# A change to a kernel

A Trainium2 kernel in raw Bass. Each change is traced through the code before it is run; then its result is given, and at the end why.

## The inputs

From the reference program:

~~~python
kernel_name = 'mk_audio_tower_d1_tok_audfeat256_r4_e2315c'
~~~

The reference program's inputs, by name, type and shape:

~~~text
x: float32 [32, 375, 64]
L0_tok_score_proj: float32 [64, 1]
L0_attn_qkv_w: float32 [192, 64]
L0_attn_qkv_b: float32 [192]
L0_attn_proj_w: float32 [64, 64]
L0_attn_proj_b: float32 [64]
L0_attn_logit_scale: float32 [8]
L0_attn_mlp1_w: float32 [96, 2]
L0_attn_mlp1_b: float32 [96]
L0_attn_mlp2_w: float32 [8, 96]
L0_attn_mlp2_b: float32 [8]
L0_ffn_gamma: float32 [64]
L0_ffn_beta: float32 [64]
L0_ffn_Wr: float32 [64, 8]
L0_ffn_br: float32 [8]
L0_ffn_W1: float32 [8, 64, 128]
L0_ffn_b1: float32 [8, 128]
L0_ffn_W2: float32 [8, 128, 64]
L0_ffn_b2: float32 [8, 64]
~~~

## The kernel

This version passes the check below. Parts that the changes do not touch are left out, as marked.

~~~python
import concourse.bass as bass
from concourse import mybir
from contextlib import ExitStack
B, N, C = 32, 375, 64
NSEL = N // 2
H, D = 8, 8
E, HID = 8, 128
META = 96
HALF = (NSEL + 1) // 2
LQ = 2 * HALF
REST = NSEL - HALF
TP, TC = 125, 3
REL = LQ + NSEL - 1
KSCALE = 16.0
WSCALE = 64.0
QW = 32
NCH, CB = 8, 4
CT = 2 * CB
EPS = 1e-5
MAGIC = float(0x5F3759DF)
class Batch:
    def __init__(self, pair, rest):
        self.pair, self.rest = pair, rest
    def __add__(self, d):
        return Batch(self.pair, self.rest + d)
    @property
    def n(self):
        return 2 * self.pair + self.rest
    @property
    def buf(self):
        return self.rest % 2
    @property
    def turn(self):
        return self.pair + self.rest // 2
    def within(self, count):
        return not isinstance(self.pair, int) or 0 <= self.n < count
def passed(eng, sem, value):
    if not isinstance(value, int) or value > 0:
        eng.wait_ge(sem, value)
def held(eng, sem, value, spare):
    passed(eng, sem, value)
    eng.sem_inc(spare, 1)
def audio_tower(nc, x, score_proj, qkv_w, qkv_b, proj_w, proj_b, logit_scale, mlp1_w, mlp1_b,
                mlp2_w, mlp2_b, gamma, beta, Wr, br, W1, b1, W2, b2, rel_log, out):
    f32, f16, i32 = mybir.dt.float32, mybir.dt.float16, mybir.dt.int32
    ALU, ACT, AX = mybir.AluOpType, mybir.ActivationFunctionType, mybir.AxisListType
    bias_dram = nc.dram_tensor("bias_scratch", (3, H, HALF, REL), f16, kind="Internal").ap()
    ctx = ExitStack()
    with ctx:
        def sb(name, shape, dt=f32):
            return ctx.enter_context(nc.sbuf_tensor(name, shape, dt))
        def ps(name, banks):
            return ctx.enter_context(nc.psum_tensor(name, [128, 512 * banks], f32))
        def sem(name):
            return ctx.enter_context(nc.semaphore(name))
        ident = sb("ident", [128, 128])
        ident16 = sb("ident16", [128, 128], f16)
        before = sb("before", [TP, TC, N])
# ... lines 59 to 62 left out
        w_qkv = sb("w_qkv", [C + 1, 3 * C])
        w_proj = sb("w_proj", [C + 1, C])
        w_raw = sb("w_raw", [META, 2, C])
        wp_raw = sb("wp_raw", [C, C])
        qk_scale = sb("qk_scale", [HALF, 2, 2, H])
        ls = sb("ls", [HALF, H])
        rel = sb("rel", [2, 2 * REL])
        m1t = sb("m1t", [2, META])
        m1b = sb("m1b", [META, 1])
        m2t = sb("m2t", [META, H])
        m2rep = sb("m2rep", [META, H, 128])
        m2b = sb("m2b", [128, H])
        m2bs = sb("m2bs", [128, H])
        hid = sb("hid", [META, 2 * REL])
        hT = sb("hT", [HID, 2, E, CT * HALF])
        hT_flat = hT[0:HALF, :, :, :].rearrange("p b e n -> p (b e n)")
        dist = hT_flat[:, 0:H * REL].rearrange("p (h w) -> p h w", h=H)
        dist16 = hT_flat[:, H * REL:H * REL + 3 * H * REL // 2].bitcast(f16).rearrange("p (r h w) -> p r h w", r=3, h=H)
        bias_q = sb("bias_q", [128, 2, H, NSEL], f16)
        bias_k = sb("bias_k", [128, 2, 2, H, LQ], f16)
        X = sb("X", [TP, 2, TC, C + 1])
# ... lines 84 to 106 left out
        V = sb("V", [128, 2, 2, H, QW])
        P = sb("P", [128, 4, 4, LQ])
# ... lines 109 to 155 left out
        s1 = ps("s1", 2)
        s2 = ps("s2", 4)
        MA = ps("MA", 1)
        MB = ps("MB", 1)
        MA16 = MA[:, :].bitcast(f16)
        MC = s2[:, 1024:1536]
# ... lines 162 to 171 left out
        S = {n: sem(n) for n in names}
# ... lines 173 to 179 left out
         out_done1) = [S[n] for n in names]
        x_loaded = [sem("x_loaded0"), sem("x_loaded1")]
        spare = sem("spare")
        out_done = [out_done0, out_done1]
        x_v = x.rearrange("b (p c) f -> b p c f", c=TC)
        FIRST, LAST = 2, B - 6
        def steps(eng, step, after=()):
            for t in range(-5, FIRST):
                step(Batch(0, t))
            with eng.Fori(FIRST // 2, LAST // 2) as k:
                step(Batch(k, 0))
                step(Batch(k, 1))
            for t in range(LAST, B + 1):
                step(Batch(0, t))
                for at, first_chunk in after:
                    if t == at:
                        first_chunk(Batch(0, 0))
        def chunk_steps(eng, step):
            for c in range(-1, 2):
                step(Batch(0, c))
            with eng.Fori(1, (NCH - 2) // 2) as k:
                step(Batch(k, 0))
                step(Batch(k, 1))
            for c in range(NCH - 2, NCH):
                step(Batch(0, c))
        block = ctx.enter_context(nc.Block())
        @block.sync
        def _(sp):
            def load_x(b):
                passed(sp, gathered, b.n - 1)
                sp.dma_start(X[:, b.buf, :, 0:C], x_v[b.n, :, :, :]).then_inc(x_loaded[b.buf], 16)
            sp.dma_start(wscore[:, :], score_proj.rearrange("f o -> o f").broadcast_to([TP, C])).then_inc(c_wscore, 16)
            load_x(Batch(0, 0))
            load_x(Batch(0, 1))
            load_x(Batch(0, 2))
            for tile in range(2):
                for part in range(2):
                    src = bass.AP(bias_dram.tensor, bias_dram.offset + part * H * HALF * REL + NSEL - 1 - HALF * tile,
                                  [[REL - 1, HALF - tile], [HALF * REL, H], [1, LQ]])
                    if tile == 0 and part == 0:
                        sp.wait_ge(const_pool, 11)
                        sp.wait_ge(bias_stored, 16)
                    sp.dma_start(bias_k[0:HALF - tile, tile, part, :, :], src).then_inc(bias_loaded, 16)
                src = bass.AP(bias_dram.tensor, bias_dram.offset + 2 * H * HALF * REL + NSEL - HALF * tile,
                              [[REL - 1, HALF], [HALF * REL, H], [1, NSEL]])
                sp.dma_start(bias_q[0:HALF, tile, :, :], src).then_inc(bias_loaded, 16)
                if tile == 0:
                    load_x(Batch(0, 3))
            with sp.Fori(2, B // 2) as k:
                load_x(Batch(k, 0))
                load_x(Batch(k, 1))
            def store(c):
                if not c.within(NCH):
                    return
                sp.wait_ge(y_out, CT * (c.n + 1))
                for half, rows in ((0, HALF), (1, REST)):
                    dst = out[bass.ds(c.n * CB, CB), half * HALF:half * HALF + rows, :].rearrange("b p f -> p b f")
                    src = yo[0:rows, c.buf, :, :].rearrange("p (b t) f -> p b t f", t=2)[:, :, half, :]
                    sp.dma_start(dst, src).then_inc(out_done[c.buf], 16)
            chunk_steps(sp, store)
            sp.wait_ge(out_done[0], 16 * NCH)
            sp.wait_ge(out_done[1], 16 * NCH)
        @block.gpsimd
        def _(pool):
            nc.gpsimd.memset(ident[:, :], 0.0).then_inc(const_pool, 1)
            nc.gpsimd.memset(tiny[:, :], -1e-37).then_inc(const_pool, 1)
            nc.gpsimd.iota(place_i[:, :], pattern=[[1, LQ]], base=0, channel_multiplier=0).then_inc(const_pool, 1)
            nc.gpsimd.iota(prio_i[:, :], pattern=[[-1, E]], base=E, channel_multiplier=0).then_inc(const_pool, 1)
            pool.wait_ge(const_pool, 4)
            nc.gpsimd.affine_select(out=ident[:, :], in_=ident[:, :], compare_op=ALU.not_equal, fill=1.0,
                                    base=0, pattern=[[-1, 128]], channel_multiplier=1).then_inc(const_pool, 1)
            for c in range(TC):
                nc.gpsimd.affine_select(out=before[:, c, :], in_=tiny[:, :], compare_op=ALU.is_gt, fill=0.0,
                                        base=c, pattern=[[-1, TC], [-3, TP]],
                                        channel_multiplier=TC).then_inc(const_pool, 1)
            for n, pad in enumerate((bias_q[64:128, :, :, :], bias_k[64:128, :, :, :, :], P[64:128, :, :, :])):
                pool.wait_ge(const_pool, 8 + n)
                nc.gpsimd.memset(pad, 0.0).then_inc(const_pool, 1)
            def newton(sems, count, base, y, v, t):
                for r in range(3):
                    nc.gpsimd.tensor_tensor(t, y, y, ALU.mult).then_inc(sems, 1)
                    pool.wait_ge(sems, base + 4 * r + 1)
                    nc.gpsimd.tensor_tensor(t, t, v, ALU.mult).then_inc(sems, 1)
                    held(pool, sems, base + 4 * r + 2, spare)
                    nc.gpsimd.tensor_scalar(t, t, -0.5, 1.5, ALU.mult, ALU.add).then_inc(sems, 1)
                    pool.wait_ge(sems, base + 4 * r + 3)
                    nc.gpsimd.tensor_tensor(y, y, t, ALU.mult).then_inc(sems, 1)
                    if r < 2 or count > 12:
                        pool.wait_ge(sems, base + 4 * r + 4)
            def step(t):
                b = t + 1
                if b.within(B):
                    pool.wait_ge(qkv_out, 2 * (b.n + 1))
                    held(pool, pv_done, 4 * (b.n - 1), spare)
                    for tile in range(2):
                        nc.gpsimd.tensor_copy(V[0:HALF, b.buf, tile, :, 0:D],
                                              qkv[:, b.buf, tile, 2 * C:3 * C].rearrange("p (h d) -> p h d", d=D)
                                              ).then_inc(v_done, 1)
                b = t + 2
                if b.within(B):
                    held(pool, t2_ready, b.n - 1, spare)
                    nc.gpsimd.memset(stack[:, b.buf, :, 0, :, 24:25].rearrange("p t h o -> p t (h o)"),
                                     0.0).then_inc(max_clear, 1)
                b = t + 5
                if b.within(B):
                    pool.wait_ge(rank_done, TC * (b.n + 1))
                    held(pool, gathered, b.n - 1, spare)
                    for c in range(TC):
                        nc.gpsimd.tensor_scalar(onehot[:, b.buf, c, :], place[:, :], rank[:, b.buf, c:c + 1],
                                                None, ALU.is_equal).then_inc(onehot_done, 1)
                turn = t + 4
                if turn.within(B + 1):
                    pool.wait_ge(norm_steps, 5 * (turn.n + 1))
                    newton(newton_done, 13, 13 * turn.n, ny[:, :], nv[:, :], nt[:, :])
                    passed(pool, stack_dve, 3 * turn.n - 5)
                    nc.gpsimd.tensor_tensor(qk_factor[:, :], ny[:, 0:4 * H],
                                            qk_scale[:, :, :, :].rearrange("p t q h -> p (t q h)"),
                                            ALU.mult).then_inc(newton_done, 1)
            pool.wait_ge(const_pool, 11)
            pool.wait_ge(const_dve, 4)
            pool.wait_ge(const_act, 7)
            steps(pool, step)
            def rows(v):
                return v.rearrange("p (o f) -> p o f", o=1).broadcast_to([HALF, CT, C])
            def affine(b):
                if not b.within(NCH):
                    return
                at = 15 * b.n
                pool.wait_ge(n_stat, 19 * (b.n + 1))
                newton(n_pool, 12, at, n_y[:, :], n_v[:, :], n_t[:, :])
                pool.wait_ge(n_normed, CT * (b.n + 1))
                nc.gpsimd.tensor_tensor(n_z[:, :, :], n_z[:, :, :], rows(gam[:, :]), ALU.mult).then_inc(n_pool, 1)
                pool.wait_ge(n_pool, at + 13)
                nc.gpsimd.tensor_tensor(n_x[:, :, :], n_z[:, :, :], rows(bet[:, :]), ALU.add).then_inc(n_pool, 1)
                pool.wait_ge(n_hi, b.n + 1)
                nc.gpsimd.tensor_tensor(xs[:, :, C:2 * C], n_x[:, :, :], xs[:, :, 0:C],
                                        ALU.subtract).then_inc(n_pool, 1)
            affine(Batch(0, 0))
            chunk_steps(pool, lambda c: affine(c + 2))
        @block.scalar
        def _(act):
            act.dma_start(rel[:, :], rel_log).then_inc(c_rel, 16)
            act.dma_start(m1t[:, :], mlp1_w.rearrange("m c -> c m"), allow_slow_non_contiguous=True).then_inc(c_mlp, 16)
            act.dma_start(m1b[:, :], mlp1_b.rearrange("(m o) -> m o", o=1)).then_inc(c_mlp, 16)
            act.dma_start(m2t[:, :], mlp2_w.rearrange("h m -> m h"), allow_slow_non_contiguous=True).then_inc(c_mlp, 16)
            act.dma_start(m2b[:, :], mlp2_b.rearrange("(o n) -> o n", o=1).broadcast_to([128, H])).then_inc(c_mlp, 16)
            for half in range(2):
                act.dma_start(w_raw[:, half, :], qkv_w[half * META:(half + 1) * META, :]).then_inc(c_qkvw, 16)
            act.dma_start(w_qkv[C:C + 1, :], qkv_b.rearrange("(o n) -> o n", o=1)).then_inc(c_qkvb, 16)
            act.dma_start(wp_raw[:, :], proj_w).then_inc(c_projw, 16)
            act.dma_start(w_proj[C:C + 1, :], proj_b.rearrange("(o n) -> o n", o=1)).then_inc(c_projb, 16)
            act.dma_start(ls[:, :], logit_scale.rearrange("(o n) -> o n", o=1).broadcast_to([HALF, H])).then_inc(c_ls, 16)
            act.wait_ge(c_mlp, 64)
            for r in range(2):
                act.wait_ge(const_pe, r + 1)
                nc.scalar.activation(hid[:, r * REL:(r + 1) * REL], s1[0:META, 512 * r:512 * r + REL], ACT.Relu,
                                     bias=m1b[:, :]).then_inc(const_act, 1)
            act.wait_ge(const_pe, 5)
            nc.scalar.activation(w_qkv[0:C, 0:META], MA[0:C, 0:META], ACT.Copy).then_inc(const_act, 1)
            nc.scalar.activation(w_qkv[0:C, META:2 * META], MA[0:C, META:2 * META], ACT.Copy).then_inc(const_act, 1)
            nc.scalar.activation(w_proj[0:C, :], MA[0:C, 192:192 + C], ACT.Copy).then_inc(const_act, 1)
            act.wait_ge(const_dve, 3)
            for half in range(2):
                nc.scalar.activation(qk_scale[:, half, 0, :], ls[:, :], ACT.Exp).then_inc(const_act, 1)
            act.wait_ge(const_dve, 4)
            for n in range(2 * H):
                r, h = n // H, n % H
                act.wait_ge(const_pe, 6 + n)
                nc.scalar.activation(dist[:, h, :] if r == 0 else dist16[:, 2, h, :], s2[0:HALF, 512 * (n % 4):512 * (n % 4) + REL], ACT.Identity,
                                     bias=m2bs[0:HALF, h:h + 1], scale=KSCALE).then_inc(const_act, 1)
            act.wait_ge(const_dve, CONST_DVE)
            act.wait_ge(const_act, CONST_ACT)
            act.dma_start(bias_dram.rearrange("r h p w -> p (r h) w"),
                          dist16.rearrange("p r h w -> p (r h) w")).then_inc(bias_stored, 16)
            def load_experts():
                act.dma_start(w1raw[0:C, :, :], W1.rearrange("e d h -> d e h")).then_inc(c_moe, 16)
                act.dma_start(w1raw[C:2 * C, :, :], W1.rearrange("e d h -> d e h")).then_inc(c_moe, 16)
                act.dma_start(wr_raw[0:C, :], Wr).then_inc(c_moe, 16)
                act.dma_start(wr_raw[C:2 * C, :], Wr).then_inc(c_moe, 16)
                act.dma_start(w2[:, :, :], W2.rearrange("e h d -> h e d")).then_inc(c_moe, 16)
                act.dma_start(b1raw[:, :], b1).then_inc(c_moe, 16)
                for row in range(2):
                    act.dma_start(b2raw[row:row + 1, :], b2.rearrange("(o e) d -> o (e d)", o=1)).then_inc(c_moe, 16)
                act.dma_start(br_b[:, :], br.rearrange("(o n) -> o n", o=1).broadcast_to([HALF, E])).then_inc(c_moe, 16)
                act.dma_start(gam[:, :], gamma.rearrange("(o n) -> o n", o=1).broadcast_to([HALF, C])).then_inc(c_moe, 16)
                act.dma_start(bet[:, :], beta.rearrange("(o n) -> o n", o=1).broadcast_to([HALF, C])).then_inc(c_moe, 16)
            def exps(b, pair):
                if not b.within(B):
                    return
                rows = HALF - pair % 2
                if isinstance(b.pair, int) and b.n == 0 and pair == 0:
                    act.wait_ge(const_pool, 11)
                passed(act, pv_done, 4 * (b.n - 1) + pair + 1)
                for k in range(2):
                    act.wait_ge(s2_ready, 8 * b.n + 2 * pair + k + 1)
                    nc.scalar.activation(P[0:rows, pair, 2 * k:2 * k + 2, :].rearrange("p j l -> p (j l)"),
                                         s2[0:rows, 512 * k:512 * k + 2 * LQ], ACT.Exp,
                                         scale=1.0 / KSCALE).then_inc(exp_done, 1)
            def step(t):
                if isinstance(t.pair, int) and t.n == -1:
                    load_experts()
                b = t + (-1)
                if b.within(B):
                    act.wait_ge(pv_done, 4 * (b.n + 1))
                    passed(act, to_ready, b.n)
                    nc.scalar.activation(oT[:, :, :], MB[:, 0:2 * LQ].rearrange("p (g l) -> p g l", g=2),
                                         ACT.Copy).then_inc(oT_out, 1)
                b = t
                if b.within(B):
# ... lines 389 to 413 left out
                if b.within(B):
# ... lines 415 to 417 left out
                    pv = MC[0:HALF, 0:6 * C].rearrange("p (t f) -> p t f", t=2)
                    nc.scalar.activation(qkv[:, b.buf, :, :], pv, ACT.Copy).then_inc(qkv_out, 1)
                    passed(act, norm_steps, 5 * b.n + 1)
                    nc.scalar.activation(sq[:, :, :], pv[:, :, 0:2 * C], ACT.Square).then_inc(qkv_out, 1)
                exps(t, 2)
                b = t + 2
                if b.within(B):
                    act.wait_ge(stack_dve, 3 * b.n + 1)
                    passed(act, t2_ready, b.n - 1)
                    nc.scalar.activation(stack[:, b.buf, :, :, :, 0:D].rearrange("p t q h d -> p (t q h) d"),
                                         qn[:, :, :].rearrange("p t (g d) -> p (t g) d", d=D),
                                         ACT.Copy).then_inc(stack_hi, 1)
                    for qk, at in ((0, D), (1, 2 * D)):
                        nc.scalar.activation(stack[:, b.buf, :, qk, :, at:at + D],
                                             qn[:, :, qk * C:(qk + 1) * C].rearrange("p t (h d) -> p t h d", d=D),
                                             ACT.Copy).then_inc(stack_hi, 1)
                exps(t, 3)
                b = t + 2
                if b.within(B):
                    act.wait_ge(t1_ready, b.n + 1)
                    passed(act, s1_ready, 8 * (b.n - 1))
                    nc.scalar.activation(qT1[:, b.buf, :, :], t1_view[:, 0, :, :],
                                         ACT.Copy).then_inc(t1_out, 1)
                    passed(act, s2_ready, 8 * (b.n - 1))
                    for hh in range(4):
                        q = slice(32 * hh, 32 * hh + 32)
                        nc.scalar.activation(kT[q, b.buf, :, hh, :],
                                             t1_view[q, 1, :, :],
                                             ACT.Copy).then_inc(t1_out, 1)
            def round_normed(b):
                act.wait_ge(n_pool, 15 * b.n + 14)
                passed(act, xsT_ready, b.n)
                nc.scalar.activation(xs[:, :, 0:C], n_x[:, :, :], ACT.Copy).then_inc(n_hi, 1)
            def copy_normed(b):
                act.wait_ge(xsT_ready, b.n + 1)
                passed(act, h_ready, E * (b.n - 1))
                passed(act, lg_ready, b.n - 1)
                nc.scalar.activation(xsT[:, b.buf, :], MA16[:, 0:CT * HALF], ACT.Copy).then_inc(xsT_out, 1)
            steps(act, step, after=((B - 1, round_normed), (B, copy_normed)))
            act.wait_ge(const_pe, 22)
            nc.scalar.activation(b1c[:, :], MB[:, 0:E], ACT.Copy).then_inc(const_act, 1)
            act.wait_ge(const_act, CONST_ACT + 1)
            def chunk(c):
                b = c + 2
                layer = c + 1
                for e in range(E):
                    if layer.within(NCH):
                        act.wait_ge(h_ready, E * layer.n + e + 1)
# ... lines 466 to 468 left out
                        nc.scalar.activation(hT[:, layer.buf, e, :].rearrange("p (k c) -> p k c", k=2), hv, ACT.Gelu,
                                             bias=b1c[:, e:e + 1], scale=1.0 / WSCALE).then_inc(gelu_done, 1)
                    if e == 4 and b.within(NCH):
                        round_normed(b)
                    if e == 6 and b.within(NCH):
                        copy_normed(b)
                if layer.within(NCH):
                    act.wait_ge(gates, 16 * layer.n + 13)
                    nc.scalar.activation(th[:, :], dif[:, :], ACT.Tanh, scale=0.5).then_inc(th_done, 1)
            chunk_steps(act, chunk)
        @block.vector
        def _(dve):
# ... lines 481 to 488 left out
            nc.vector.memset(V[:, :, :, :, :], 0.0)
            nc.vector.memset(stack[:, :, :, :, :, :], 0.0).then_inc(const_dve, 1)
            dve.wait_ge(const_pool, 8)
            nc.vector.tensor_copy(ident16[:, :], ident[:, :])
            nc.vector.tensor_copy(place[:, :], place_i[:, :])
            nc.vector.tensor_copy(prio[:, :], prio_i[:, :])
            dve.wait_ge(const_dve, 1)
            nc.vector.memset(stack[:, :, :, 1, :, 24:25].rearrange("p b t h o -> p (b t) (h o)"), 1.0)
            nc.vector.memset(V[0:HALF, :, :, :, D:D + 1].rearrange("p b t h o -> p (b t) (h o)"), 1.0).then_inc(const_dve, 1)
            dve.wait_ge(c_ls, 16)
            nc.vector.tensor_scalar(ls[:, :], ls[:, :], LOG100, None, ALU.min).then_inc(const_dve, 1)
            dve.wait_ge(c_mlp, 64)
            nc.vector.tensor_scalar(m2bs[:, :], m2b[:, :], KSCALE, None, ALU.mult)
            nc.vector.tensor_copy(m2rep[:, :, :], m2t[:, :].rearrange("p (h o) -> p h o", o=1)
                                  .broadcast_to([META, H, 128])).then_inc(const_dve, 1)
            for h in range(H):
                dve.wait_ge(const_act, 8 + h)
                nc.vector.tensor_copy(dist16[:, 0, h, :], dist[:, h, :]).then_inc(const_dve, 1)
                dve.wait_ge(const_dve, 5 + 2 * h)
                nc.vector.tensor_tensor(dist16[:, 1, h, :], dist[:, h, :], dist16[:, 0, h, :],
                                        ALU.subtract).then_inc(const_dve, 1)
            def prepare_experts():
                dve.wait_ge(c_moe, 176)
                nc.vector.tensor_scalar(w1raw[:, :, :], w1raw[:, :, :], WSCALE, None, ALU.mult)
                nc.vector.tensor_scalar(wr_raw[:, :], wr_raw[:, :], WSCALE, None, ALU.mult).then_inc(const_dve, 1)
                dve.wait_ge(const_dve, CONST_DVE + 1)
                nc.vector.tensor_copy(w1s[:, :, 0, :], w1raw[:, :, :])
                nc.vector.tensor_copy(wrs[:, 0, :], wr_raw[:, :])
                nc.vector.tensor_copy(b2hl[:, 0, :], b2raw[:, :]).then_inc(const_dve, 1)
                dve.wait_ge(const_dve, CONST_DVE + 2)
                nc.vector.tensor_tensor(w1s[:, :, 1, :], w1raw[:, :, :], w1s[:, :, 0, :], ALU.subtract)
                nc.vector.tensor_tensor(wrs[:, 1, :], wr_raw[:, :], wrs[:, 0, :], ALU.subtract)
                nc.vector.tensor_tensor(b2hl[:, 1, :], b2raw[:, :], b2hl[:, 0, :], ALU.subtract).then_inc(const_dve, 1)
                dve.wait_ge(const_dve, CONST_DVE + 3)
                nc.vector.tensor_scalar(b2rows[0:2, :], b2hl[:, 1, :], ident[0:2, 1:2], None, ALU.mult).then_inc(const_dve, 1)
                dve.wait_ge(const_dve, CONST_DVE + 4)
                nc.vector.scalar_tensor_tensor(b2rows[0:2, :], b2hl[:, 0, :], ident[0:2, 0:1], b2rows[0:2, :], ALU.mult,
                                               ALU.add).then_inc(const_dve, 1)
            def split_max(b, n):
                if not b.within(B):
                    return
                half, j = n // 4, n % 4
                dve.wait_ge(s1_ready, 8 * b.n + n + 1)
                nc.vector.tensor_reduce(stack[:, b.buf, half, 0, 2 * j:2 * j + 2, 24:25],
                                        s1[0:HALF, 512 * (n % 2):512 * (n % 2) + 2 * NSEL].rearrange("p (h m) -> p h m", h=2),
                                        AX.X, ALU.max, negate=True).then_inc(neg_max, 1)
            def step(t):
                if isinstance(t.pair, int) and t.n == 0:
                    prepare_experts()
                squares = sq[:, :, :].rearrange("p t (g d) -> p (t g) d", d=D)
                scored, gated, turn, normed, last = t + 5, t + 4, t + 3, t + 2, t + (-1)
                if (t + 5).within(B):
# ... lines 541 to 543 left out
                    nc.vector.tensor_tensor(prod[:, :, :], X[:, b.buf, :, 0:C],
                                            wscore[:, :].rearrange("p (o f) -> p o f", o=1).broadcast_to([TP, TC, C]),
                                            ALU.mult).then_inc(score, 1)
                if (t + 5).within(B):
                    b = t + 5
# ... lines 549 to 630 left out
                if normed.within(B):
                    b = normed
                    dve.wait_ge(stack_hi, 3 * b.n + 1)
                    for qk, at in ((0, 2 * D), (1, D)):
                        nc.vector.tensor_tensor(stack[:, b.buf, :, qk, :, at:at + D],
                                                qn[:, :, qk * C:(qk + 1) * C].rearrange("p t (h d) -> p t h d", d=D),
                                                stack[:, b.buf, :, qk, :, 0:D], ALU.subtract).then_inc(stack_dve, 1)
                if (t + 4).within(B + 1):
                    dve.wait_ge(norm_steps, p + 4)
# ... lines 640 to 645 left out
                split_max(t + 1, 7)
            def statistics(b):
                if isinstance(b.pair, int):
                    dve.wait_ge(h_done, CB * (b.n + 1))
                src = hsel[:, bass.ds(b.n * CB, CB), :, :].rearrange("p b t f -> p (b t) f")
                for j in range(CT):
                    nc.vector.bn_stats(n_stats[:, j, :], src[:, j, :]).then_inc(n_stat, 1)
                held(dve, n_stat, 19 * b.n + 8, spare)
                for j in range(CT):
                    nc.vector.bn_aggr(n_mv[:, j, :], n_stats[:, j, :]).then_inc(n_stat, 1)
                dve.wait_ge(n_stat, 19 * b.n + 16)
                nc.vector.tensor_scalar(n_v[:, :], n_mv[:, :, 1], 1.0 + EPS, EPS * EPS, ALU.mult, ALU.add).then_inc(n_stat, 1)
                dve.wait_ge(n_stat, 19 * b.n + 17)
                nc.vector.tensor_scalar(n_i[:, :], n_v[:, :].bitcast(i32), 1, None,
                                        ALU.logical_shift_right).then_inc(n_stat, 1)
                dve.wait_ge(n_stat, 19 * b.n + 18)
                nc.vector.tensor_scalar(n_y[:, :].bitcast(i32), n_i[:, :], -1.0, MAGIC, ALU.mult,
                                        ALU.add).then_inc(n_stat, 1)
            def normed(b):
                dve.wait_ge(n_pool, 15 * b.n + 12)
                for j in range(CT):
                    hb = hsel[:, bass.ds(b.n * CB + j // 2, 1), j % 2, :].rearrange("p o f -> p (o f)")
                    nc.vector.tensor_scalar(n_z[:, j, :], hb, n_mv[:, j, 0:1], n_y[:, j:j + 1], ALU.subtract,
                                            ALU.mult).then_inc(n_normed, 1)
            dve.wait_ge(c_wscore, 16)
            steps(dve, step, after=((B - 2, statistics), (B - 1, normed)))
            dve.wait_ge(h_done, B)
            def weight(c, j):
                if not c.within(NCH):
                    return
                if j == 0:
                    dve.wait_ge(gates, 16 * (c.n + 1))
                dve.wait_ge(y_ready, CT * c.n + j + 1)
                passed(dve, y_sum, CT * c.n + j - 1)
                nc.vector.tensor_tensor(yw[:, j % 2, :, :],
                                        s1[0:HALF, 512 * (j % 2):512 * (j % 2) + 512].rearrange("p (e d) -> p e d", e=E),
                                        wfull[:, c.buf, j, :].rearrange("p (e o) -> p e o", o=1).broadcast_to([HALF, E, C]),
                                        ALU.mult).then_inc(y_read, 1)
            def total(c, j):
                if not c.within(NCH):
                    return
                dve.wait_ge(y_read, CT * c.n + j + 1)
                nc.vector.tensor_reduce(yr[:, j % 2, :].rearrange("p (d o) -> p d o", o=1),
                                        yw[:, j % 2, :, :].rearrange("p e d -> p d e"), AX.X, ALU.add).then_inc(y_sum, 1)
            def residual(c, j):
                if not c.within(NCH):
                    return
                dve.wait_ge(y_sum, CT * c.n + j + 1)
                hb = hsel[:, bass.ds(c.n * CB + j // 2, 1), j % 2, :].rearrange("p o f -> p (o f)")
                nc.vector.tensor_tensor(yo[:, c.buf, j, :], yr[:, j % 2, :], hb, ALU.add).then_inc(y_out, 1)
            def b8(v):
                return v.rearrange("p (t o) -> p t o", o=1).broadcast_to([HALF, CT, E])
            def over_e(v):
                return v.rearrange("p (o e) -> p o e", o=1).broadcast_to([HALF, CT, E])
            def choose(b, i):
# ... lines 701 to 703 left out
                if i == 0:
                    dve.wait_ge(lg_ready, b.n + 1)
                    nc.vector.scalar_tensor_tensor(lg[:, :, :], MA[0:HALF, 0:CT * E].rearrange("p (t e) -> p t e", e=E),
                                                   1.0 / WSCALE, over_e(br_b[:, :]), ALU.mult, ALU.add).then_inc(gates, 1)
                    return
                dve.wait_ge(gates, k + i)
# ... lines 710 to 725 left out
                elif i == 12:
                    nc.vector.tensor_tensor(dif[:, :], top1[:, :], top2[:, :], ALU.subtract).then_inc(gates, 1)
                elif i == 13:
                    dve.wait_ge(th_done, b.n + 1)
                    nc.vector.tensor_scalar(wa[:, :], th[:, :], 0.5, 0.5, ALU.mult, ALU.add)
                    nc.vector.tensor_scalar(wb[:, :], th[:, :], -0.5, 0.5, ALU.mult, ALU.add).then_inc(gates, 1)
                elif i == 14:
                    nc.vector.tensor_tensor(oh1[:, :, :], oh1[:, :, :], b8(wa[:, :]), ALU.mult)
                    nc.vector.tensor_tensor(oh2[:, :, :], oh2[:, :, :], b8(wb[:, :]), ALU.mult).then_inc(gates, 1)
                else:
                    nc.vector.tensor_tensor(wfull[:, b.buf, :, :], oh1[:, :, :], oh2[:, :, :], ALU.add).then_inc(gates, 1)
# ... lines 737 to 752 left out
                    if j == 2 and b.within(NCH):
                        normed(b)
                residual(c, CT - 1)
                for i in range(13, 16):
                    choose(c + 1, i)
            chunk_steps(dve, chunk)
        @block.tensor
        def _(pe):
            mm = nc.tensor.matmul
            pe.wait_ge(c_rel, 16)
            pe.wait_ge(c_mlp, 64)
            for r in range(2):
                mm(s1[0:META, 512 * r:512 * r + REL], m1t[:, :], rel[:, r * REL:(r + 1) * REL], start=True,
                   stop=True).then_inc(const_pe, 1)
            pe.wait_ge(const_pool, 5)
            pe.wait_ge(c_qkvw, 32)
            pe.wait_ge(c_projw, 16)
            for r in range(2):
                nc.tensor.transpose(MA[0:C, r * META:(r + 1) * META], w_raw[:, r, :], ident[0:META, 0:META]).then_inc(const_pe, 1)
            nc.tensor.transpose(MA[0:C, 192:192 + C], wp_raw[:, :], ident[0:C, 0:C]).then_inc(const_pe, 1)
            pe.wait_ge(const_act, 2)
            pe.wait_ge(const_dve, 4)
            for n in range(2 * H):
                r, h = n // H, n % H
                if n >= 4:
                    pe.wait_ge(const_act, 7 + n - 3)
                mm(s2[:, 512 * (n % 4):512 * (n % 4) + REL], m2rep[:, h, :], hid[:, r * REL:(r + 1) * REL], start=True,
                   stop=True).then_inc(const_pe, 1)
            def row_max(b, n):
                if not b.within(B):
                    return
                half, j = n // 4, n % 4
                g, hh = j // 2, 2 * (j % 2)
                if n < 2:
                    pe.wait_ge(t1_out, 5 * b.n + 3 + 2 * n)
                if isinstance(b.pair, int) and b.n == 0 and n == 0:
                    pe.wait_ge(bias_loaded, 16 * 6)
                passed(pe, neg_max, 8 * b.n + n - 1)
                o = s1[0:HALF, 512 * (n % 2):512 * (n % 2) + 2 * NSEL]
                mm(o, ident16[:, 0:HALF], bias_q[:, half, 2 * j:2 * j + 2, :].rearrange("p h m -> p (h m)"),
                   start=True, stop=False)
                mm(o.rearrange("p (h m) -> p h m", h=2), qT1[:, b.buf, g, half * HALF:(half + 1) * HALF],
                   kT[:, b.buf, g, hh:hh + 2, 0:NSEL], start=False, stop=True).then_inc(s1_ready, 1)
            def logits(b, u):
                if not b.within(B):
# ... lines 798 to 924 left out
            def transpose_normed(b):
                pe.wait_ge(n_pool, 15 * (b.n + 1))
                passed(pe, gates, 16 * (b.n - 1) + 1)
                for i in range(CT):
                    last = nc.tensor.transpose(MA16[:, i * HALF:(i + 1) * HALF], xs[:, i, :], ident16[0:HALF, 0:HALF])
                last.then_inc(xsT_ready, 1)
            def route(b):
                pe.wait_ge(xsT_out, b.n + 1)
                for i in range(CT):
                    for part in range(2):
                        last = mm(MA[0:HALF, i * E:(i + 1) * E], xsT[:, b.buf, i * HALF:(i + 1) * HALF],
                                  wrs[:, part, :], start=part == 0, stop=part == 1)
                last.then_inc(lg_ready, 1)
            pe.wait_ge(const_act, CONST_ACT)
            pe.wait_ge(const_dve, CONST_DVE)
            pe.wait_ge(c_qkvb, 16)
            pe.wait_ge(c_projb, 16)
            steps(pe, step)
            transpose_normed(Batch(0, 0))
            pe.wait_ge(c_moe, 176)
            pe.wait_ge(h_done, B)
            nc.tensor.transpose(MB[:, 0:E], b1raw[:, :], ident[0:E, 0:E]).then_inc(const_pe, 1)
            pe.wait_ge(const_dve, CONST_DVE + 5)
            route(Batch(0, 0))
            def first(c, e):
                if not c.within(NCH):
                    return
                if e == 0:
                    pe.wait_ge(xsT_out, c.n + 1)
                passed(pe, gelu_done, E * c.n + e - 1)
                for k in range(2):
                    at = 1024 * (e % 2) + 512 * k
                    for part in range(2):
                        last = mm(s2[:, at:at + 376], w1s[:, e, part, :], xsT[:, c.buf, 376 * k:376 * (k + 1)],
                                  start=part == 0, stop=part == 1)
                last.then_inc(h_ready, 1)
            def second(c, j):
                if not c.within(NCH):
                    return
                if j == 0:
                    pe.wait_ge(gelu_done, E * (c.n + 1))
                passed(pe, y_read, CT * c.n + j - 1)
                o = s1[0:HALF, 512 * (j % 2):512 * (j % 2) + 512]
                mm(o, ones16[:, :], b2rows[:, :], start=True, stop=True)
                for e in range(E):
                    last = mm(o[:, e * C:(e + 1) * C], hT[:, c.buf, e, j * HALF:(j + 1) * HALF], w2[:, e, :],
                              start=False, stop=True, skip_group_check=True)
                last.then_inc(y_ready, 1)
            def chunk(c):
                b = c + 2
                for j in range(CT):
                    first(c + 1, j)
                    second(c, j)
                    if j == 6 and b.within(NCH):
                        transpose_normed(b)
                if b.within(NCH):
                    route(b)
            chunk_steps(pe, chunk)
LOG100 = 4.605170185988092
CONST_DVE = 4 + 2 * H
CONST_ACT = 7 + 2 * H
_INS = ["x", "L0_tok_score_proj", "L0_attn_qkv_w", "L0_attn_qkv_b", "L0_attn_proj_w", "L0_attn_proj_b",
# ... lines 987 to 989 left out
def kernel(**inputs):
# ... lines 991 to 998 left out
    for name in _INS:
        a = np.ascontiguousarray(inputs[name])
        arrays[f"in_{name}_dram"] = a
        args.append(nc.dram_tensor(f"in_{name}_dram", a.shape, mybir.dt.from_np(a.dtype), kind="ExternalInput").ap())
    arrays["rel_log_dram"] = rel_log
    args.append(nc.dram_tensor("rel_log_dram", rel_log.shape, mybir.dt.float32, kind="ExternalInput").ap())
    args.append(nc.dram_tensor("out_dram", (B, NSEL, C), mybir.dt.float32, kind="ExternalOutput").ap())
# ... lines 1006 to 1009 left out
~~~

## The check

Each version is built for the chip and then run in the instruction-level simulator with its race detector on. The run must end, and the outputs must be finite and agree with the reference within bounds. A version can fail by a data race, a semaphore race, a deadlock, NaN or inf, wrong values, a read of memory that it has not written, or a refusal by the build. The simulator fills memory that was never written with NaN and refuses most reads of bytes that still belong to an earlier tile.

## Change 1, to the kernel above

~~~diff
--- before.py
+++ after.py
@@ -186,14 +186,17 @@
         def steps(eng, step, after=()):
             for t in range(-5, FIRST):
                 step(Batch(0, t))
+                for at, work in after:
+                    if t == at:
+                        work()
             with eng.Fori(FIRST // 2, LAST // 2) as k:
                 step(Batch(k, 0))
                 step(Batch(k, 1))
             for t in range(LAST, B + 1):
                 step(Batch(0, t))
-                for at, first_chunk in after:
+                for at, work in after:
                     if t == at:
-                        first_chunk(Batch(0, 0))
+                        work()
         def chunk_steps(eng, step):
             for c in range(-1, 2):
                 step(Batch(0, c))
@@ -212,6 +215,7 @@
             load_x(Batch(0, 0))
             load_x(Batch(0, 1))
             load_x(Batch(0, 2))
+            load_x(Batch(0, 3))
             for tile in range(2):
                 for part in range(2):
                     src = bass.AP(bias_dram.tensor, bias_dram.offset + part * H * HALF * REL + NSEL - 1 - HALF * tile,
@@ -223,9 +227,8 @@
                 src = bass.AP(bias_dram.tensor, bias_dram.offset + 2 * H * HALF * REL + NSEL - HALF * tile,
                               [[REL - 1, HALF], [HALF * REL, H], [1, NSEL]])
                 sp.dma_start(bias_q[0:HALF, tile, :, :], src).then_inc(bias_loaded, 16)
-                if tile == 0:
-                    load_x(Batch(0, 3))
-            with sp.Fori(2, B // 2) as k:
+                load_x(Batch(0, 4 + tile))
+            with sp.Fori(3, B // 2) as k:
                 load_x(Batch(k, 0))
                 load_x(Batch(k, 1))
             def store(c):
@@ -252,9 +255,6 @@
                 nc.gpsimd.affine_select(out=before[:, c, :], in_=tiny[:, :], compare_op=ALU.is_gt, fill=0.0,
                                         base=c, pattern=[[-1, TC], [-3, TP]],
                                         channel_multiplier=TC).then_inc(const_pool, 1)
-            for n, pad in enumerate((bias_q[64:128, :, :, :], bias_k[64:128, :, :, :, :], P[64:128, :, :, :])):
-                pool.wait_ge(const_pool, 8 + n)
-                nc.gpsimd.memset(pad, 0.0).then_inc(const_pool, 1)
             def newton(sems, count, base, y, v, t):
                 for r in range(3):
                     nc.gpsimd.tensor_tensor(t, y, y, ALU.mult).then_inc(sems, 1)
@@ -295,10 +295,15 @@
                     nc.gpsimd.tensor_tensor(qk_factor[:, :], ny[:, 0:4 * H],
                                             qk_scale[:, :, :, :].rearrange("p t q h -> p (t q h)"),
                                             ALU.mult).then_inc(newton_done, 1)
-            pool.wait_ge(const_pool, 11)
-            pool.wait_ge(const_dve, 4)
-            pool.wait_ge(const_act, 7)
-            steps(pool, step)
+            def pads():
+                pool.wait_ge(onehot_done, TC)
+                for n, pad in enumerate((bias_q[64:128, :, :, :], bias_k[64:128, :, :, :, :], P[64:128, :, :, :])):
+                    pool.wait_ge(const_pool, 8 + n)
+                    nc.gpsimd.memset(pad, 0.0).then_inc(const_pool, 1)
+                pool.wait_ge(const_pool, 11)
+                pool.wait_ge(const_act, 7)
+            pool.wait_ge(const_dve, 2)
+            steps(pool, step, after=((-5, pads),))
             def rows(v):
                 return v.rearrange("p (o f) -> p o f", o=1).broadcast_to([HALF, CT, C])
             def affine(b):
@@ -329,28 +334,34 @@
             act.dma_start(wp_raw[:, :], proj_w).then_inc(c_projw, 16)
             act.dma_start(w_proj[C:C + 1, :], proj_b.rearrange("(o n) -> o n", o=1)).then_inc(c_projb, 16)
             act.dma_start(ls[:, :], logit_scale.rearrange("(o n) -> o n", o=1).broadcast_to([HALF, H])).then_inc(c_ls, 16)
-            act.wait_ge(c_mlp, 64)
-            for r in range(2):
-                act.wait_ge(const_pe, r + 1)
-                nc.scalar.activation(hid[:, r * REL:(r + 1) * REL], s1[0:META, 512 * r:512 * r + REL], ACT.Relu,
-                                     bias=m1b[:, :]).then_inc(const_act, 1)
-            act.wait_ge(const_pe, 5)
-            nc.scalar.activation(w_qkv[0:C, 0:META], MA[0:C, 0:META], ACT.Copy).then_inc(const_act, 1)
-            nc.scalar.activation(w_qkv[0:C, META:2 * META], MA[0:C, META:2 * META], ACT.Copy).then_inc(const_act, 1)
-            nc.scalar.activation(w_proj[0:C, :], MA[0:C, 192:192 + C], ACT.Copy).then_inc(const_act, 1)
-            act.wait_ge(const_dve, 3)
-            for half in range(2):
-                nc.scalar.activation(qk_scale[:, half, 0, :], ls[:, :], ACT.Exp).then_inc(const_act, 1)
-            act.wait_ge(const_dve, 4)
-            for n in range(2 * H):
-                r, h = n // H, n % H
-                act.wait_ge(const_pe, 6 + n)
-                nc.scalar.activation(dist[:, h, :] if r == 0 else dist16[:, 2, h, :], s2[0:HALF, 512 * (n % 4):512 * (n % 4) + REL], ACT.Identity,
-                                     bias=m2bs[0:HALF, h:h + 1], scale=KSCALE).then_inc(const_act, 1)
-            act.wait_ge(const_dve, CONST_DVE)
-            act.wait_ge(const_act, CONST_ACT)
-            act.dma_start(bias_dram.rearrange("r h p w -> p (r h) w"),
-                          dist16.rearrange("p r h w -> p (r h) w")).then_inc(bias_stored, 16)
+            def distances(r):
+                for n in range(r * H, (r + 1) * H):
+                    h = n % H
+                    act.wait_ge(const_pe, 6 + n)
+                    nc.scalar.activation(dist[:, h, :] if r == 0 else dist16[:, 2, h, :],
+                                         s2[0:HALF, 512 * (n % 4):512 * (n % 4) + REL], ACT.Identity,
+                                         bias=m2bs[0:HALF, h:h + 1], scale=KSCALE).then_inc(const_act, 1)
+            def hidden_layer():
+                act.wait_ge(c_mlp, 64)
+                for r in range(2):
+                    act.wait_ge(const_pe, r + 1)
+                    nc.scalar.activation(hid[:, r * REL:(r + 1) * REL], s1[0:META, 512 * r:512 * r + REL], ACT.Relu,
+                                         bias=m1b[:, :]).then_inc(const_act, 1)
+                act.wait_ge(const_pe, 5)
+                nc.scalar.activation(w_qkv[0:C, 0:META], MB[0:C, 0:META], ACT.Copy).then_inc(const_act, 1)
+                nc.scalar.activation(w_qkv[0:C, META:2 * META], MB[0:C, META:2 * META], ACT.Copy).then_inc(const_act, 1)
+                nc.scalar.activation(w_proj[0:C, :], MB[0:C, 192:192 + C], ACT.Copy).then_inc(const_act, 1)
+                act.wait_ge(const_dve, 3)
+                for half in range(2):
+                    nc.scalar.activation(qk_scale[:, half, 0, :], ls[:, :], ACT.Exp).then_inc(const_act, 1)
+                act.wait_ge(const_dve, 4)
+                distances(0)
+            def store_distances():
+                distances(1)
+                act.wait_ge(const_dve, CONST_DVE)
+                act.wait_ge(const_act, CONST_ACT)
+                act.dma_start(bias_dram.rearrange("r h p w -> p (r h) w"),
+                              dist16.rearrange("p r h w -> p (r h) w")).then_inc(bias_stored, 16)
             def load_experts():
                 act.dma_start(w1raw[0:C, :, :], W1.rearrange("e d h -> d e h")).then_inc(c_moe, 16)
                 act.dma_start(w1raw[C:2 * C, :, :], W1.rearrange("e d h -> d e h")).then_inc(c_moe, 16)
@@ -453,7 +464,9 @@
                 passed(act, h_ready, E * (b.n - 1))
                 passed(act, lg_ready, b.n - 1)
                 nc.scalar.activation(xsT[:, b.buf, :], MA16[:, 0:CT * HALF], ACT.Copy).then_inc(xsT_out, 1)
-            steps(act, step, after=((B - 1, round_normed), (B, copy_normed)))
+            steps(act, step, after=((-5, hidden_layer), (-4, store_distances),
+                                    (B - 1, lambda: round_normed(Batch(0, 0))),
+                                    (B, lambda: copy_normed(Batch(0, 0)))))
             act.wait_ge(const_pe, 22)
             nc.scalar.activation(b1c[:, :], MB[:, 0:E], ACT.Copy).then_inc(const_act, 1)
             act.wait_ge(const_act, CONST_ACT + 1)
@@ -495,18 +508,19 @@
             dve.wait_ge(const_dve, 1)
             nc.vector.memset(stack[:, :, :, 1, :, 24:25].rearrange("p b t h o -> p (b t) (h o)"), 1.0)
             nc.vector.memset(V[0:HALF, :, :, :, D:D + 1].rearrange("p b t h o -> p (b t) (h o)"), 1.0).then_inc(const_dve, 1)
-            dve.wait_ge(c_ls, 16)
-            nc.vector.tensor_scalar(ls[:, :], ls[:, :], LOG100, None, ALU.min).then_inc(const_dve, 1)
-            dve.wait_ge(c_mlp, 64)
-            nc.vector.tensor_scalar(m2bs[:, :], m2b[:, :], KSCALE, None, ALU.mult)
-            nc.vector.tensor_copy(m2rep[:, :, :], m2t[:, :].rearrange("p (h o) -> p h o", o=1)
-                                  .broadcast_to([META, H, 128])).then_inc(const_dve, 1)
-            for h in range(H):
-                dve.wait_ge(const_act, 8 + h)
-                nc.vector.tensor_copy(dist16[:, 0, h, :], dist[:, h, :]).then_inc(const_dve, 1)
-                dve.wait_ge(const_dve, 5 + 2 * h)
-                nc.vector.tensor_tensor(dist16[:, 1, h, :], dist[:, h, :], dist16[:, 0, h, :],
-                                        ALU.subtract).then_inc(const_dve, 1)
+            def bias_parts():
+                dve.wait_ge(c_ls, 16)
+                nc.vector.tensor_scalar(ls[:, :], ls[:, :], LOG100, None, ALU.min).then_inc(const_dve, 1)
+                dve.wait_ge(c_mlp, 64)
+                nc.vector.tensor_scalar(m2bs[:, :], m2b[:, :], KSCALE, None, ALU.mult)
+                nc.vector.tensor_copy(m2rep[:, :, :], m2t[:, :].rearrange("p (h o) -> p h o", o=1)
+                                      .broadcast_to([META, H, 128])).then_inc(const_dve, 1)
+                for h in range(H):
+                    dve.wait_ge(const_act, 8 + h)
+                    nc.vector.tensor_copy(dist16[:, 0, h, :], dist[:, h, :]).then_inc(const_dve, 1)
+                    dve.wait_ge(const_dve, 5 + 2 * h)
+                    nc.vector.tensor_tensor(dist16[:, 1, h, :], dist[:, h, :], dist16[:, 0, h, :],
+                                            ALU.subtract).then_inc(const_dve, 1)
             def prepare_experts():
                 dve.wait_ge(c_moe, 176)
                 nc.vector.tensor_scalar(w1raw[:, :, :], w1raw[:, :, :], WSCALE, None, ALU.mult)
@@ -668,7 +682,8 @@
                     nc.vector.tensor_scalar(n_z[:, j, :], hb, n_mv[:, j, 0:1], n_y[:, j:j + 1], ALU.subtract,
                                             ALU.mult).then_inc(n_normed, 1)
             dve.wait_ge(c_wscore, 16)
-            steps(dve, step, after=((B - 2, statistics), (B - 1, normed)))
+            steps(dve, step, after=((-5, bias_parts), (B - 2, lambda: statistics(Batch(0, 0))),
+                                    (B - 1, lambda: normed(Batch(0, 0)))))
             dve.wait_ge(h_done, B)
             def weight(c, j):
                 if not c.within(NCH):
@@ -759,25 +774,32 @@
         @block.tensor
         def _(pe):
             mm = nc.tensor.matmul
-            pe.wait_ge(c_rel, 16)
-            pe.wait_ge(c_mlp, 64)
-            for r in range(2):
-                mm(s1[0:META, 512 * r:512 * r + REL], m1t[:, :], rel[:, r * REL:(r + 1) * REL], start=True,
-                   stop=True).then_inc(const_pe, 1)
-            pe.wait_ge(const_pool, 5)
-            pe.wait_ge(c_qkvw, 32)
-            pe.wait_ge(c_projw, 16)
-            for r in range(2):
-                nc.tensor.transpose(MA[0:C, r * META:(r + 1) * META], w_raw[:, r, :], ident[0:META, 0:META]).then_inc(const_pe, 1)
-            nc.tensor.transpose(MA[0:C, 192:192 + C], wp_raw[:, :], ident[0:C, 0:C]).then_inc(const_pe, 1)
-            pe.wait_ge(const_act, 2)
-            pe.wait_ge(const_dve, 4)
-            for n in range(2 * H):
-                r, h = n // H, n % H
-                if n >= 4:
-                    pe.wait_ge(const_act, 7 + n - 3)
-                mm(s2[:, 512 * (n % 4):512 * (n % 4) + REL], m2rep[:, h, :], hid[:, r * REL:(r + 1) * REL], start=True,
-                   stop=True).then_inc(const_pe, 1)
+            def distances(r):
+                for n in range(r * H, (r + 1) * H):
+                    if n >= 4:
+                        pe.wait_ge(const_act, 7 + n - 3)
+                    mm(s2[:, 512 * (n % 4):512 * (n % 4) + REL], m2rep[:, n % H, :], hid[:, r * REL:(r + 1) * REL],
+                       start=True, stop=True).then_inc(const_pe, 1)
+            def hidden_layer():
+                pe.wait_ge(c_rel, 16)
+                pe.wait_ge(c_mlp, 64)
+                for r in range(2):
+                    mm(s1[0:META, 512 * r:512 * r + REL], m1t[:, :], rel[:, r * REL:(r + 1) * REL], start=True,
+                       stop=True).then_inc(const_pe, 1)
+                pe.wait_ge(const_pool, 5)
+                pe.wait_ge(c_qkvw, 32)
+                pe.wait_ge(c_projw, 16)
+                for r in range(2):
+                    nc.tensor.transpose(MB[0:C, r * META:(r + 1) * META], w_raw[:, r, :], ident[0:META, 0:META]).then_inc(const_pe, 1)
+                nc.tensor.transpose(MB[0:C, 192:192 + C], wp_raw[:, :], ident[0:C, 0:C]).then_inc(const_pe, 1)
+                pe.wait_ge(const_act, 2)
+                pe.wait_ge(const_dve, 4)
+                distances(0)
+            def rest_of_setup():
+                distances(1)
+                pe.wait_ge(const_act, 7)
+                pe.wait_ge(c_qkvb, 16)
+                pe.wait_ge(c_projb, 16)
             def row_max(b, n):
                 if not b.within(B):
                     return
@@ -935,11 +957,8 @@
                         last = mm(MA[0:HALF, i * E:(i + 1) * E], xsT[:, b.buf, i * HALF:(i + 1) * HALF],
                                   wrs[:, part, :], start=part == 0, stop=part == 1)
                 last.then_inc(lg_ready, 1)
-            pe.wait_ge(const_act, CONST_ACT)
-            pe.wait_ge(const_dve, CONST_DVE)
-            pe.wait_ge(c_qkvb, 16)
-            pe.wait_ge(c_projb, 16)
-            steps(pe, step)
+            pe.wait_ge(const_pool, 5)
+            steps(pe, step, after=((-5, hidden_layer), (-4, rest_of_setup)))
             transpose_normed(Batch(0, 0))
             pe.wait_ge(c_moe, 176)
             pe.wait_ge(h_done, B)
~~~

### Trace

1. Hunks in order.
   - `steps`: `after` callbacks take no argument and also run in the opening range -5..1.
   - sync: `load_x(3)` moves before the bias loads, `load_x(4 + tile)` follows each `bias_q` load, and the loop starts at k=3. X slots, `gathered`.
   - gpsimd: the three pad memsets move behind step -5 as `pads`. The waits before `steps` become `const_dve >= 2`, and `const_act >= 7` moves into `pads`.
   - scalar: setup is split into `hidden_layer` (after -5) and `store_distances` (after -4). Weight copies read MB instead of MA.
   - vector: `bias_parts` runs after -5.
   - tensor: `hidden_layer` after -5, `rest_of_setup` after -4, transposes go to MB. The waits `const_act >= 23` and `const_dve >= 20` are gone. `const_pool >= 5` comes before step -5.

2. Callback times. The opening range is t=-5..1 and the tail is 26..32. The values -5 and -4 occur only in the first, 30, 31 and 32 only in the second. The lambdas call `statistics`, `normed`, `round_normed` and `copy_normed` with `Batch(0, 0)` as before. Each callback runs exactly once.

3. X loads. Before: 0, 1, 2, 3, then k=2..15 gave 4..31. Now: 0..3, then 4 and 5, then k=3..15 gives 6..31. No batch is missed or doubled. Load n waits for `gathered >= n-1`, so slot n%2 is free of batch n-2.

4. Can the earlier loads block the bias loads in a cycle? `load_x(3)` needs `gathered >= 2`, and `load_x(4)`, which precedes the tile 1 bias loads, needs 3. PE needs `bias_loaded >= 96` in `row_max` of batch 0. Vector calls `split_max(t + 1, 7)`, so that row work belongs to t=-1. The gather of batch 2 must come before it. Vector scores batch t+5 and must have its X load, which itself needs the gather of batch t+3. Scoring batch 4 at t=-1 thus needs the gather of batch 2 by then. The PE order inside `step` is left out. The visible lags fit a gather before `row_max`, though no printed PE line proves it.

5. Gpsimd. Step -5 reads `place`, which vector writes before the increment that makes `const_dve` 2; `pool.wait_ge(const_dve, 2)` covers it. V and stack memsets lie before the same count. At t=-5, turn = -1 is skipped, so `qk_scale` is first read at t=-4, after `pads` has waited for `const_act >= 7`. Hidden layer gives 2, weight copies 5, Exp 7. The count is right.

6. Pads. `bias_q[64:128]` and `bias_k[64:128]` overlap the DMA rows 64..93. Sync still waits for `const_pool >= 11` before the first bias load, and `exps` waits for 11 before its first write to P. Counts run 8→9→10→11, with waits for 8, 9 and 10. `onehot_done >= 3` is met by the three operations of batch 0. No pad wait feeds back into step -5.

7. Cross-engine order in setup. PE `hidden_layer` needs `const_dve >= 4`, from vector's `bias_parts` after step -5. That needs c_ls and c_mlp only. Then PE distances 0..3 run; n=4 waits for `const_act >= 8` and n=7 for 11. Scalar needs `const_pe >= 6+n`, and PE has 2+3=5 before them. Vector h waits for 8+h, up to 15, all from scalar `distances(0)`. Scalar waits for `const_dve >= 20` only after step -4, and `bias_parts` ends at 4+16=20 before vector's step -4. No circle appears among printed lines.

8. MB in place of MA. PE writes MB columns 0..255 after step -5. Scalar copies them by `const_act` 5. PE passes `const_act >= 8` at n=4 before step -4, so a later MB write is behind those reads. The transposes are fp32 and fit one 2 KiB bank. The first `MB[:, 0:2 * LQ]` use is for batch 0 much later.

9. First step of PE. It needs `ident`, finished at `const_pool` 5. `before` is finished at 8, and vector still waits for 8 in its opening. The PE score lines are left out, so whether PE reads `before` cannot be seen. Its value, -1e-37 against 0, fits a vector comparison.

10. s2 banks. `distances(0)` leaves n=4..7 in banks 0..3. `distances(1)` n=8 waits for 12, n=10 for 14 and n=15 for 19. Each bank's previous distance was read. Scalar reads n=12..15 as counts 20..23. The removed `pe.wait_ge(const_act, CONST_ACT)` waited for 23; the new `const_act >= 7` is already implied by 19. Can PE write MC, bank 2, while scalar still reads n=14 (count 22)?

11. MC holds qkv in 384 columns, copied by scalar as `qkv[:, b.buf, :, :]`. Its squares wait for `norm_steps` of turn b.n, so qkv of batch 0 falls at t=-3, directly after `rest_of_setup`. PE must first have batch 0's gathered operand in SBUF. If scalar makes that copy at t=-3, its queue follows `store_distances`, and PE's wait then covers count 23. If vector makes it, or scalar at t=-4, nothing printed orders the two. The copy is left out among scalar's and vector's missing lines. The Trainium skill's page on PSUM says a write and a read in one bank and quadrant collide, so this is the main exposed place.

12. Other removed waits. w_qkv and w_proj copies are covered by `const_act >= 7`, bias rows by `c_qkvb` and `c_projb`. ident16 and the V and stack constants are covered by PE's `const_dve >= 4`. `bias_stored` waits for scalar 23 and vector 20. `dist` aliases hT, whose expert use is far later. s1 is reused for the hidden layer after step -5 and read by `const_act` 2, before any row work.

13. Weighing. Semaphore counts, load lists and the setup chain agree. The riskiest access is the first MC write against the distance read of n=14; the line that would close it is unseen, though a scalar copy of the operand at t=-3 would. A second, smaller risk is the gather order against tile 1's bias loads. No fault follows from printed lines, so a pass is forecast; a PSUM race would be the likeliest failure.

Verdict before the run: it passes the check (chance of passing: 66 in 100).

### Result

The version failed with a data race.

~~~text
PsumBankConflict: PSUM bank conflict (core 0): PE WRITE(s2) and the earlier Activation READ(s2) both use PSUM bank 4, partitions 0-31, and nothing orders them: the earlier instruction is Activation instruction #35 and engine PE is only synchronized with Activation instructions through #32.
Prior Instruction I-1069 : ACT Activation wait:S[const_pe]>=20 out=[dt.float16@hT_set+14212:[[24064, 94], [1, 374]]] in=[dt.float32@s2_set+1024:[[2048, 94], [1, 374]], dt.float32@m2bs_set+6:[[8, 94], [1, 1]], 16, 0] func=ActivationFunctionType.Identity  update:S[const_act]++1
Current Instruction I-4204 :  PE Matmult out=[dt.float32@s2_set+1024:[[2048, 64], [1, 94]]] in=[dt.float32@ident_set:[[128, 94], [1, 94]], dt.float32@xn_set:[[128, 94], [1, 64]]] start_tensor_calc=True stop_tensor_calc=True is_transpose=True tile_size=(128, 64) tile_position=(0, 0) 
~~~

## Trying a fix

Steps 10 and 11 found this fault: Activation #35, behind `const_pe` 20, is n=14, `const_act` 22; the PE write is a transpose of `xn`. PE's last wait, 19, covers only n=11, #32. `rest_of_setup` must wait for `CONST_ACT`, which also covers n=15's bank.

~~~diff
--- before.py
+++ after.py
@@ -798,5 +798,5 @@
             def rest_of_setup():
                 distances(1)
-                pe.wait_ge(const_act, 7)
+                pe.wait_ge(const_act, CONST_ACT)
                 pe.wait_ge(c_qkvb, 16)
                 pe.wait_ge(c_projb, 16)
~~~

Count 23 arrives only after the reads of n=14 and n=15, so every later PE write to `s2` is ordered behind them. No new cycle arises: n=15 already made PE wait for 19 inside `store_distances`, and the remaining four activations need only matmuls issued before the wait. The earlier setup overlap stays. The remaining risk is a second fault in a left-out step line, such as another PSUM bank or the load order. Chance of passing: 85 in 100.

The patched version passed the check.

The run confirms that ordering PE behind all of scalar's distance reads removes the race, and it shows no second fault; the patched version was not run on a chip. It cures the fault. It gives up only the overlap of PE's later steps with scalar's reads n=12 to 15. The cause's "PE's last wait, 19" is false: `const_act >= 7` comes after it, though 19 is the highest count waited for. PE's wait for 19 stands in its own `distances(1)`, called from `rest_of_setup`; `store_distances` is scalar's function, in which that count is reached. Steps 10 and 11 raised this bank as the main exposed place but did not settle that it races.

## Why change 1 failed

A write by one engine must be ordered against another engine's read of the same PSUM bank and quadrant, and, on a semaphore that only rises, a wait for a count no higher than one that the engine has already waited for orders nothing more. Before the change, `pe.wait_ge(const_act, CONST_ACT)` ahead of `steps(pe, step)` protected these reads. The Trainium skill's PSUM page gives the hardware rule: TensorE writing and ScalarE reading one bank and quadrant at once raises `PSUM_COLLISION`. A chip would be exposed whenever the two overlap.

The trace in hindsight. Step 10 had the arithmetic: "the new `const_act >= 7` is already implied by 19", with n=14 at count 22 and MC in bank 2. Step 11 then went wrong. It took "MC holds qkv" as the first use and allowed that a scalar copy at t=-3 might order it, so the race was left as a possibility. The blamed writer is instead a transpose of `xn`.

The printed diff was enough to rank the removed guard above a pass, though that transpose and any wait before it stand in left-out lines. It deleted `pe.wait_ge(const_act, CONST_ACT)`, the only printed PE wait on `const_act` above 19 before the steps, and MC aliases s2. `c_qkvb` and `c_projb` are DMA counts and say nothing of scalar's reads. Step 13 put a pass first although no printed line closed n=14, and it repeated step 11's error in saying that a scalar copy of the operand at t=-3 would close it: the reported transpose is ordered behind no such copy.

Step 4's second risk, the gather order against tile 1's bias loads, did not show: the patched version keeps those lines and its run ended.

To carry over. When a setup-wide wait is lowered as setup moves among the steps, recount the highest value the engine's remaining waits reach and compare it with the last access by the other engine to every buffer that the engine overwrites, in PSUM by bank and quadrant, aliases such as MC included. If those accesses run past that value, the lowered wait is the likely fault unless another wait covers them.
